# A change to a kernel

A Trainium2 kernel in raw Bass. Each change is traced through the code before it is run; then its result is given, and at the end why.

## The inputs

From the reference program:

~~~python
kernel_name = 'mk_macaron_d4_jaxref_r8_a52e1c'
~~~

The reference program's inputs, by name, type and shape:

~~~text
L0_attn_x: float32 [8, 256, 128]
L0_attn_w_qkv: float32 [128, 384]
L0_attn_w_out: float32 [128, 128]
L0_ffn_wqkv: float32 [2, 128, 1536]
L0_ffn_q_scale: float32 [2, 64]
L0_ffn_k_scale: float32 [2, 64]
L0_ffn_wo: float32 [2, 512, 128]
L0_ffn_ln_g: float32 [2, 128]
L0_ffn_ln_b: float32 [2, 128]
L0_ffn_w1: float32 [2, 128, 682]
L0_ffn_b1: float32 [2, 682]
L0_ffn_w2: float32 [2, 341, 128]
L0_ffn_b2: float32 [2, 128]
L1_attn_w_qkv: float32 [128, 384]
L1_attn_b_qkv: float32 [384]
L1_attn_w_out: float32 [128, 128]
L1_attn_b_out: float32 [128]
L1_ffn_W_fc: float32 [512, 128]
L1_ffn_W_proj: float32 [128, 512]
L2_attn_random_phases: float32 [128]
L2_attn_W_mag: float32 [128, 128]
L2_attn_b_mag: float32 [128]
L2_attn_W_q: float32 [128, 128]
L2_attn_b_q: float32 [128]
L2_attn_ln_g: float32 [512]
L2_attn_ln_b: float32 [512]
L2_attn_W1: float32 [256, 512]
L2_attn_b1: float32 [256]
L2_attn_W2: float32 [128, 256]
L2_attn_b2: float32 [128]
L2_ffn_W: float32 [128, 128]
L2_ffn_b: float32 [128]
L2_ffn_V_r: float32 [128, 32]
L2_ffn_C: float32 [128, 32]
L3_attn_gamma: float32 [128]
L3_attn_w_qkva: float32 [384, 128]
L3_ffn_ln1_g: float32 [128]
L3_ffn_ln1_b: float32 [128]
L3_ffn_ln2_g: float32 [128]
L3_ffn_ln2_b: float32 [128]
L3_ffn_mha_wq: float32 [2, 128, 16, 8]
L3_ffn_mha_bq: float32 [2, 16, 8]
L3_ffn_mha_wk: float32 [2, 128, 16, 8]
L3_ffn_mha_bk: float32 [2, 16, 8]
L3_ffn_mha_wv: float32 [2, 128, 16, 8]
L3_ffn_mha_bv: float32 [2, 16, 8]
L3_ffn_mha_wo: float32 [2, 16, 8, 128]
L3_ffn_mha_bo: float32 [2, 128]
L3_ffn_mha_rw: float32 [128, 2]
L3_ffn_mha_rb: float32 [2]
L3_ffn_ffn_rw: float32 [128, 8]
L3_ffn_ffn_rb: float32 [8]
L3_ffn_fw1: float32 [8, 128, 256]
L3_ffn_fw2: float32 [8, 256, 128]
~~~

## The kernel

This version passes the check below. Parts that the changes do not touch are left out, as marked.

~~~python
from contextlib import ExitStack
import numpy as np
import concourse.bass as bass
from concourse import mybir
F32 = mybir.dt.float32
BF16 = mybir.dt.bfloat16
U32 = mybir.dt.uint32
ALU = mybir.AluOpType
ACT = mybir.ActivationFunctionType
AXX = mybir.AxisListType.X
P = 128
BATCH, SEQ = 8, 256
TOKENS = BATCH * SEQ
CHUNK = 512
NCHUNK = TOKENS // CHUNK
PER = CHUNK // SEQ
# ... lines 17 to 20 left out
INNER = L0_HEADS * L0_DIM
# ... lines 22 to 24 left out
HEADS, KD = 16, P // 16
# ... lines 26 to 28 left out
    at, out = 0, {}
# ... lines 30 to 47 left out
PARTS, STACKS = 3, 4
# ... lines 49 to 64 left out
        self.sem, self.base = sem, base
# ... lines 66 to 69 left out
        self.eng, self.sem, self.n = eng, sem, 0
    def did(self, inst):
        inst.then_inc(self.sem, 1)
        self.n += 1
    def wait_ge(self):
        self.eng.wait_ge(self.sem, self.n)
class Arena:
    def __init__(self, whole, columns):
        self.whole, self.columns, self.used = whole, columns, 0
    def take(self, columns, rows=P):
        at = self.used
# ... lines 81 to 83 left out
    def take_bf16(self, columns, rows=P):
# ... lines 85 to 91 left out
class Kern:
    def __init__(self, nc, ctx, ins, out):
# ... lines 94 to 106 left out
        self.whole = self.sbuf("arena", [P, self.arena_n])
        self.ps = ctx.enter_context(nc.psum_tensor("ps", [P, BANKS, BANK], F32))
        self.scratch = nc.dram_tensor("scratch", (STACKS, 2 * (PARTS + 2), P, SEQ), BF16, kind="Internal").ap()
# ... lines 110 to 119 left out
    def sbuf(self, name, shape, dtype=F32):
# ... lines 121 to 132 left out
    def K(self, name):
        at, n = CONST[name]
        return self.const[:, at:at + n]
    def C(self, name):
        return self.cols[:, COL[name]:COL[name] + 1]
    def wp(self, group, name):
        at, n = W[group][name]
        return self.wt[group][:, at:at + n]
    def mm(self, o, lhsT, rhs, start=True, stop=True):
        return self.nc.tensor.matmul(o, lhsT, rhs, start=start, stop=stop, skip_group_check=True)
# ... lines 143 to 145 left out
        self.arena = k.arena()
    def sig(self, name, per):
        return self.k.flag(name, per)
    def wait_ge(self, eng, flag, n):
        if n > 0:
            eng.wait_ge(flag.sem, flag.at(n))
# ... lines 152 to 161 left out
class Norm(Stage):
    def __init__(self, k, src, dst, eps, sq, sd, scale=None, shift=None):
        super().__init__(k, "norm")
        self.src, self.dst, self.eps, self.sq, self.sd, self.scale, self.shift = src, dst, eps, sq, sd, scale, shift
        self.centered, self.squared, self.summed = self.sig("centered", NCHUNK), self.sig("squared", NCHUNK), self.sig("summed", NCHUNK)
        self.logged, self.inverted = self.sig("logged", NCHUNK), self.sig("inverted", NCHUNK)
        self.done = self.sig("done", NCHUNK)
    def sig(self, name, per):
        return self.k.flag(f"norm_{name}", per)
    def wait_done(self, eng, c):
        self.wait_ge(eng, self.done, c + 1)
    def tensor(self, eng, src_ready=None):
        k, ps = self.k, self.k.ps
        for c in range(NCHUNK + 1):
            if c < NCHUNK:
                if src_ready is not None:
                    src_ready(eng, c)
                k.mm(ps[:, 2 * c, :], k.K("center"), self.src[:, chunk(c)]).then_inc(self.centered.sem, 1)
            if c > 0:
                self.wait_ge(eng, self.squared, c)
                k.mm(ps[:, 2 * c - 1, :], k.K("mean"), self.sq[:, chunk(c - 1)]).then_inc(self.summed.sem, 1)
    def scalar(self, eng):
        k, ps, S = self.k, self.k.ps, self.k.nc.scalar
        S.preload_act_table_set("natural_log_exp_and_others")
        for c in range(NCHUNK + 1):
            if c < NCHUNK:
                self.wait_ge(eng, self.centered, c + 1)
                S.activation(self.sq[:, chunk(c)], ps[:, 2 * c, :], ACT.Square).then_inc(self.squared.sem, 1)
            if c > 0:
                sd = self.sd[:, chunk(c - 1)]
                self.wait_ge(eng, self.summed, c)
                S.activation(sd, ps[:, 2 * c - 1, :], ACT.Ln, bias=k.C(self.eps)).then_inc(self.logged.sem, 1)
                self.wait_ge(eng, self.logged, c)
                S.activation(sd, sd, ACT.Exp, scale=-0.5).then_inc(self.inverted.sem, 1)
    def vector(self, eng, ch):
        k, ps, V = self.k, self.k.ps, self.k.nc.vector
        for c in range(NCHUNK):
            self.wait_ge(eng, self.inverted, c + 1)
            d = self.dst[:, chunk(c)]
            if self.scale is None:
                h = V.tensor_tensor(d, ps[:, 2 * c, :], self.sd[:, chunk(c)], ALU.mult)
            else:
                ch.did(V.scalar_tensor_tensor(d, ps[:, 2 * c, :], k.C(self.scale), self.sd[:, chunk(c)], ALU.mult, ALU.mult))
                ch.wait_ge()
                h = V.tensor_scalar(d, d, k.C(self.shift), None, ALU.add)
# ... lines 207 to 223 left out
class L0Attend(Stage):
    GROUPS, BLOCKS, TILES = 2 * BATCH, 8, 4
    def __init__(self, k, l):
        super().__init__(k, "l0_attend")
        a = self.arena
        self.l, self.w = l, f"L0f{l}"
        self.H = [a.take(CHUNK) for _ in range(2)]
        self.tabs = [a.take(2 * SEQ).rearrange("p (t s) -> p t s", t=2) for _ in range(4)]
# ... lines 232 to 238 stand in the diff
        self.oT = [a.take(4 * SEQ).rearrange("p (j s) -> p j s", j=4) for _ in range(2)]
        self.rn = [a.take(64).rearrange("p (x m) -> p x m", x=4) for _ in range(2)]
        self.mx, self.negm, self.total, self.rinv = ([a.take(8) for _ in range(2)] for _ in range(4))
        C, N, G = NCHUNK, self.BLOCKS * NCHUNK, self.GROUPS
        self.low_shifted, self.high_shifted = self.sig("low_shifted", C), self.sig("high_shifted", C)
# ... lines 244 to 249 stand in the diff
        self.exped, self.inverted, self.scaled, self.turned, self.turn_copied = (
# ... lines 251 to 281 stand in the diff
        self.wait_ge(eng, self.normed, 4 * c)
        for half in range(2):
            for m in range(4):
                o = k.mm(k.ps[32 * m:32 * m + 32, 7, :], k.K("headsum"), self.sq[2 * m + half], start=half == 0, stop=half == 1)
        o.then_inc(self.norm_summed.sem, 1)
    def score(self, eng, G):
        k, ps, mm = self.k, self.k.ps, self.k.mm
        b, g, at = G // 2, G % 2, G // 2 % PER * SEQ
        y = self.y[b // PER % 2]
        self.wait_ge(eng, self.placed, self.BLOCKS * (b // PER) + 4)
# ... lines 292 to 295 left out
        for half in range(2):
            for j in range(4):
                rows = slice(32 * j, 32 * j + 32)
                mm(ps[:, j, 0:P], y[rows, 2 * g + half, at:at + P], y[rows, 4 + 2 * g + half, at:at + P], start=False, stop=half == 1)
        for half in range(2):
            for w in range(2):
                q0 = at + P + w * WINDOW
                for j in range(4):
                    rows = slice(32 * j, 32 * j + 32)
                    o = mm(ps[w * WINDOW:(w + 1) * WINDOW, j, P:SEQ], y[rows, 2 * g + half, q0:q0 + WINDOW], self.keys(y[rows, 4 + 2 * g + half, at:at + SEQ], w),
# ... lines 306 to 310 left out
    def turn(self, eng, q):
        k, G, p = self.k, q // 2, q % 2
        self.wait_ge(eng, self.scaled, q + 1)
        if p:
            self.wait_ge(eng, self.turn_copied, q)
        else:
            self.wait_ge(eng, self.o_copied, G)
        self.wait_ge(eng, self.added, (G - 1) // 2)
        for j in range(2):
            for t in range(2):
                o = k.nc.tensor.transpose(k.ps[:, 6, (2 * j + t) * P:(2 * j + t + 1) * P], self.prob[G % 2][:, 2 * p + j, t, :], k.K("ident"))
        o.then_inc(self.turned.sem, 1)
    def weigh(self, eng, G):
        k, mm = self.k, self.k.mm
        b, g = G // 2, G % 2
        self.wait_ge(eng, self.turn_copied, 2 * G + 2)
        self.wait_ge(eng, self.mixed, 32 * (b + 1))
        va = self.va[b % 3]
        for p in range(2):
            pt = self.probT[(2 * G + p) % 4]
            for x, (t, s0, n) in enumerate(((0, 0, P), (1, 0, WINDOW), (1, WINDOW, WINDOW))):
                for j in range(2):
                    h, at = 4 * g + 2 * p + j, p * SEQ + t * P + s0
                    o = mm(k.ps[L0_DIM * j:L0_DIM * (j + 1), 6, at:at + n], va[:, x, h * L0_DIM:(h + 1) * L0_DIM], pt[:, j, t, s0:s0 + n])
        o.then_inc(self.weighed.sem, 1)
    def sum_heads(self, eng, b):
        k = self.k
        self.wait_ge(eng, self.o_copied, min(2 * b + 3, self.GROUPS))
        for j in range(4):
            o = k.mm(k.ps[:, 6, 0:SEQ], k.wp(self.w, "wo")[:, j * P:(j + 1) * P], self.oT[b % 2][:, j, :], start=j == 0, stop=j == 3)
        o.then_inc(self.summed.sem, 1)
    def tensor(self, eng, ch):
# ... lines 343 to 393 stand in the diff
        rn = self.rn[b // PER % 2]
        if p == 0:
            self.wait_ge(eng, self.topped, G + 1)
        self.wait_ge(eng, self.turned, 2 * (G - 2) + p + 1)
        for j in (2 * p, 2 * p + 1):
            for t in range(2):
                at = 2 * j + t
# ... lines 401 to 457 stand in the diff
        self.k.nc.vector.tensor_copy(self.probT[q % 4].rearrange("p j t s -> p (j t s)"), self.k.ps[:, 6, :]).then_inc(self.turn_copied.sem, 1)
    def invert(self, eng, ch, q):
        G, at = q // 2, q % 2 * 4
        self.wait_ge(eng, self.exped, q + 1)
        self.k.nc.vector.reciprocal(self.rinv[G % 2][:, at:at + 4], self.total[G % 2][:, at:at + 4]).then_inc(self.inverted.sem, 1)
    def shift_high(self, eng, c):
        self.wait_ge(eng, self.valued, self.TILES * (c - 1))
        dv, sv = seqs(self.H[c % 2][64:P, :]), seqs(self.k.X0[64:P, chunk(c)])
        V = self.k.nc.vector
        V.memset(dv[:, :, 0:1], 0.0)
        V.tensor_copy(dv[:, :, 1:SEQ], sv[:, :, 0:SEQ - 1]).then_inc(self.high_shifted.sem, 1)
    def vector(self, eng, ch):
        k, ps, V, l = self.k, self.k.ps, self.k.nc.vector, self.l
        self.shift_high(eng, 0)
        for x, name in enumerate("qk"):
            cos, sin = k.K(f"cos_{name}"), k.K(f"sin_{name}")
            for half in range(2):
                tab, col = self.tabs[2 * x + half], k.C(f"L0_{name}s{l}_{half}")
                V.tensor_scalar(tab[:, 0, :], cos, col, None, ALU.mult)
# ... lines 477 to 484 stand in the diff
                self.wait_ge(eng, self.scored, G + 1)
                ch.did(V.tensor_reduce(self.mx[G % 2], ps[:, 0:4, 0:SEQ].rearrange("p j (t s) -> p j t s", t=2), AXX, ALU.max))
                ch.wait_ge()
                V.scalar_tensor_tensor(self.negm[G % 2].rearrange("p (j t) -> p j t", t=2), self.mx[G % 2].rearrange("p (j t) -> p j t", t=2), -1.0, rq,
                                       ALU.mult, ALU.mult).then_inc(self.topped.sem, 1)
            b = self.batch_at(G)
            if b is not None:
# ... lines 492 to 526 stand in the diff
            self.wait_ge(eng, self.spread, PER * c + b + 1)
# ... lines 528 to 538 stand in the diff
        y = self.y[c % 2]
        self.wait_ge(eng, self.rotated, 2 * z + 2)
        self.wait_ge(eng, self.scored, 4 * (c - 1))
        G.tensor_tensor(y[:, i, :], first[:, 0, :], second[:, 1, :], ALU.add).then_inc(self.placed.sem, 1)
        G.tensor_tensor(y[:, i + 1, :], second[:, 0, :], first[:, 1, :], ALU.add).then_inc(self.placed.sem, 1)
    def scale(self, eng, q):
        G, p = q // 2, q % 2
        pr = self.prob[G % 2][:, 2 * p:2 * p + 2].rearrange("p j t s -> p (j t) s")
        rinv = self.rinv[G % 2][:, 4 * p:4 * p + 4].unsqueeze(2).to_broadcast([P, 4, P])
        self.wait_ge(eng, self.inverted, q + 1)
        self.k.nc.gpsimd.tensor_tensor(pr, pr, rinv, ALU.mult).then_inc(self.scaled.sem, 1)
# ... lines 550 to 556 stand in the diff
        for b in range(BATCH):
            va = self.va[b % 3]
            self.wait_ge(eng, self.v_copied, 2 * b + 2)
            self.wait_ge(eng, self.mixed, 32 * b)
            eng.dma_start(va[0:64, 1, :], va[0:64, 2, :]).then_inc(self.mixed.sem, 16)
# ... lines 562 to 580 stand in the diff
        a = self.arena
        self.l, self.w, self.last = l, f"L0f{l}", last
        self.H2, self.N2 = a.take(TOKENS), a.take(TOKENS)
        self.norm = Norm(k, self.H2, self.N2, "eps5", a.take(TOKENS), a.take(TOKENS), f"L0_lg{l}", f"L0_lb{l}")
# ... lines 585 to 589 left out
    def tensor(self, eng, ch):
        k, ps, mm = self.k, self.k.ps, self.k.mm
        w1, w2 = k.wp(self.w, "w1"), k.wp(self.w, "w2")
# ... lines 593 to 613 left out
    def scalar(self, eng, ch):
        k, ps, S = self.k, self.k.ps, self.k.nc.scalar
# ... lines 616 to 618 left out
        for c in range(NCHUNK):
            for j, (at, n) in enumerate(HID_BLOCKS):
# ... lines 621 to 623 left out
                S.activation(self.g[j % 2][0:n, :], ps[0:n, 2 * (j % 2) + 1, :], ACT.Gelu,
                             bias=k.C(f"L0_b1{self.l}_{3 + j}")[0:n, :]).then_inc(self.gelued.sem, 1)
    def vector(self, eng, ch):
        k, ps, V = self.k, self.k.ps, self.k.nc.vector
# ... lines 628 to 630 left out
        for c in range(NCHUNK):
            cs = chunk(c)
            self.wait_ge(eng, self.down, c - 1)
            for j, (at, n) in enumerate(HID_BLOCKS):
                self.wait_ge(eng, self.gelued, 3 * c + j + 1)
                V.scalar_tensor_tensor(self.hh[c % 2][0:n, j * CHUNK:(j + 1) * CHUNK], ps[0:n, 2 * (j % 2), :],
                                       k.C(f"L0_b1{self.l}_{j}")[0:n, :], self.g[j % 2][0:n, :], ALU.add, ALU.mult).then_inc(self.gated.sem, 1)
            self.wait_ge(eng, self.down, c + 1)
            x = V.scalar_tensor_tensor(k.X0[:, cs], ps[:, 4 + c % 2, :], k.C(f"L0_b2{self.l}"), k.X0[:, cs], ALU.add, ALU.add)
# ... lines 640 to 643 left out
class L0Scan(Stage):
    def __init__(self, k):
# ... lines 646 to 652 left out
        self.projected, self.copied = self.sig("projected", 3 * NCHUNK), self.sig("copied", 2 * NCHUNK)
        self.keyed, self.added = self.sig("keyed", 2 * NCHUNK), self.sig("added", NCHUNK)
        self.weighed, self.out, self.done = self.sig("weighed", 2 * NCHUNK), self.sig("out", NCHUNK), self.sig("done", NCHUNK)
    def tensor(self, eng, ch):
        k, ps, mm = self.k, self.k.ps, self.k.mm
# ... lines 658 to 661 left out
        for i, (wn, dn) in enumerate((("kT", "dft_k1"), ("kT", "dft_k2"), ("vT", "dft_v1"), ("vT", "dft_v2"), ("qT", "dft_v1"), ("qT", "dft_v2"))):
            mm(ps[:, i // 4, (i % 4) * P:(i % 4 + 1) * P], k.wp("L0a", wn), k.K(dn))
        mm(ps[:, 1, 2 * P:3 * P], k.K("idft1"), k.wp("L0a", "out"))
        mm(ps[:, 1, 3 * P:4 * P], k.K("idft2"), k.wp("L0a", "out")).then_inc(self.folded.sem, 1)
        self.wait_ge(eng, self.fold_copied, 1)
        for c in range(NCHUNK):
            self.norm.wait_done(eng, max(c, 2))
            for i in range(6):
# ... lines 670 to 676 left out
                if i % 2 == 1:
                    m.then_inc(self.projected.sem, 1)
# ... lines 679 to 684 left out
    def scalar(self, eng, ch):
        k, ps, S = self.k, self.k.ps, self.k.nc.scalar
# ... lines 687 to 690 left out
        for c in range(NCHUNK):
            self.wait_ge(eng, self.projected, 3 * c + 1)
            S.activation(self.k1[:, chunk(c)], ps[:, 0, :], ACT.Copy).then_inc(self.copied.sem, 1)
            S.activation(self.t2[:, chunk(c)], ps[:, 1, :], ACT.Copy).then_inc(self.copied.sem, 1)
    def vector(self, eng, ch):
        k, ps, V = self.k, self.k.ps, self.k.nc.vector
# ... lines 697 to 700 left out
        for c in range(NCHUNK):
# ... lines 702 to 704 left out
            self.wait_ge(eng, self.projected, 3 * c + 2)
# ... lines 706 to 711 left out
            self.wait_ge(eng, self.projected, 3 * c + 3)
# ... lines 713 to 717 left out
        G = self.k.nc.gpsimd
# ... lines 719 to 721 left out
class Spike(Stage):
# ... lines 723 to 729 left out
        self.up, self.relued, self.squared = (self.sig(n, 4 * NCHUNK) for n in ("up", "relued", "squared"))
        self.down, self.copied = self.sig("down", NCHUNK), self.sig("copied", NCHUNK)
    def tensor(self, eng, ch):
        k, ps, mm = self.k, self.k.ps, self.k.mm
# ... lines 734 to 736 left out
        for c in range(NCHUNK):
            self.norm.wait_done(eng, max(c, 1))
            for j in range(4):
                self.wait_ge(eng, self.relued, 4 * c + j - 3)
                mm(ps[:, j, :], k.wp("L1f", "fcT")[:, j * P:(j + 1) * P], self.h[:, chunk(c)]).then_inc(self.up.sem, 1)
# ... lines 742 to 744 left out
            for j in range(4):
                self.wait_ge(eng, self.squared, 4 * c + j + 1)
                m = mm(ps[:, ob, :], k.wp("L1f", "projT")[:, j * P:(j + 1) * P], self.relu[c % 2][:, j * CHUNK:(j + 1) * CHUNK], start=j == 0, stop=j == 3)
            m.then_inc(self.down.sem, 1)
    def scalar(self, eng, ch):
        k, ps, S = self.k, self.k.ps, self.k.nc.scalar
        self.norm.scalar(eng)
        for c in range(NCHUNK):
            self.wait_ge(eng, self.down, c - 1)
            for j in range(4):
# ... lines 755 to 758 left out
                S.activation(r, r, ACT.Square).then_inc(self.squared.sem, 1)
# ... lines 760 to 762 left out
        k, V = self.k, self.k.nc.vector
# ... lines 764 to 779 left out
class SmallHeads(Stage):
    PAIRS, QUADS, LAG = HEADS // 2, HEADS // 4, 25
    STACKS, ROWS = STACKS, KD * len(SLOTS)
    def __init__(self, k, name, group, tag, members, causal):
# ... lines 784 to 787 left out
        self.whole = [a.take(TOKENS) for _ in range(self.STACKS)]
# ... lines 789 to 795 left out
        self.va = [a.take(2 * HEADS * 3 * (KD + 1)).rearrange("p (n d) -> p n d", n=2 * HEADS) for _ in range(3)]
# ... lines 797 to 805 left out
        self.scale = float(1.0 / np.sqrt(np.float32(KD)))
        self.n1 = P if causal else SEQ
        U, H = self.units, HEADS
        self.cleared, self.opened = self.sig("cleared", 1), self.sig("opened", 1)
        self.projected, self.biased, self.low = (self.sig(n, U) for n in ("projected", "biased", "low"))
        self.valued, self.v_copied = self.sig("valued", U), self.sig("v_copied", U)
# ... lines 812 to 823 left out
    def steps(self):
        for s in range(-2 * HEADS, HEADS * (self.units + 2) + 12):
            yield s, s // HEADS, s % HEADS
    def pair_at(self, s):
        g = (s - self.LAG) // 2
        return g if s % 2 and 0 <= g < self.PAIRS * self.units else None
# ... lines 830 to 839 left out
    def heads_tensor(self, eng):
        k_, ps, mm, T, U = self.k, self.k.ps, self.k.mm, self.k.nc.tensor, self.units
        for s, k, i in self.steps():
# ... lines 843 to 845 left out
            if i == 0 and self.is_unit(u):
                self.wait_ge(eng, self.biased, u)
                self.wait_ge(eng, self.v_copied, k)
# ... lines 849 to 855 left out
                o.then_inc(self.projected.sem, 1)
# ... lines 857 to 866 left out
            if i == 5 and self.is_unit(u):
                self.wait_ge(eng, self.raw_copied, u + 1)
                self.wait_ge(eng, self.mx_copied, min(k, U))
                self.wait_ge(eng, self.v_copied, min(k, U))
# ... lines 871 to 875 left out
            if i == 7 and self.is_unit(k):
# ... lines 877 to 882 left out
                o.then_inc(self.valued.sem, 1)
            if i == 9 and self.is_unit(u):
                self.wait_ge(eng, self.scaled, u + 1)
                self.wait_ge(eng, self.v_copied, min(k + 1, U))
# ... lines 887 to 892 left out
            if self.is_unit(k):
                e, q, kk = i % 2, self.q[k % self.STACKS], self.kk[k % self.STACKS]
                rows = slice(64 * e, 64 * e + self.ROWS)
# ... lines 896 to 904 left out
            if g is not None:
                u, x = g // self.PAIRS, g % self.PAIRS
                q, kk, bank = self.q[u % self.STACKS], self.kk[u % self.STACKS], 2 + 2 * (g % 2)
# ... lines 908 to 911 left out
                for t, (st, cnt, at) in enumerate(((0, SEQ, 0), (SEQ - self.n1, self.n1, SEQ))):
                    for e in range(2):
                        rows = slice(64 * e, 64 * e + self.ROWS + PARTS)
# ... lines 915 to 917 left out
            if w is not None:
# ... lines 919 to 922 left out
                if x == 0:
                    self.wait_ge(eng, self.v_copied, u + 1)
# ... lines 925 to 933 left out
    def heads_scalar(self, eng):
        k_, ps, S = self.k, self.k.ps, self.k.nc.scalar
        for s, k, i in self.steps():
# ... lines 937 to 939 left out
            if i == 0 and self.is_unit(u):
                self.wait_ge(eng, self.projected, u + 1)
# ... lines 942 to 952 left out
            if i == 7 and self.is_unit(k):
                self.wait_ge(eng, self.valued, k + 1)
# ... lines 955 to 958 left out
                self.values_scalar(k).then_inc(self.v_copied.sem, 1)
# ... lines 960 to 964 left out
            if g is not None:
                bank, both = 2 + 2 * (g % 2), SEQ + self.n1
                self.wait_ge(eng, self.shifted, g + 1)
                self.wait_ge(eng, self.weighed, (g - 4) // 2 + 1)
                S.activation(self.pt[g % 4][:, :, 0:both], ps[:, bank:bank + 2, 0:both], ACT.Exp, scale=self.scale).then_inc(self.exped.sem, 1)
# ... lines 970 to 975 left out
    def heads_vector(self, eng, ch):
        ps, V = self.k.ps, self.k.nc.vector
        for s, k, i in self.steps():
# ... lines 979 to 991 left out
            if i == 5 and self.is_unit(u):
                self.wait_ge(eng, self.turned, u + 1)
                rows = ps[:, 7, :].rearrange("p (a d) -> p a d", d=32)[:, :, 0:2 * (KD + 1)].rearrange("p a (j d) -> p a j d", j=2)
# ... lines 995 to 997 left out
                V.tensor_tensor(self.ctx.rearrange("p (a j d) -> p a j d", j=2, d=KD), rows[:, :, :, 0:KD],
                                self.rinv.unsqueeze(3).to_broadcast([P, HEADS, 2, KD]), ALU.mult).then_inc(self.scaled.sem, 1)
# ... lines 1000 to 1002 left out
    def heads_gpsimd(self, eng, ch):
        G, U = self.k.nc.gpsimd, self.units
# ... lines 1005 to 1040 left out
    def sync(self, eng):
        U = self.units
        for k in range(-2, U + 1):
# ... lines 1044 to 1051 left out
            if self.is_unit(u):
                i, turn = u % self.STACKS, u // self.STACKS
                scratch, out, stacked = self.k.scratch[i], self.parts_out[i], self.stacked[i]
                self.wait_ge(eng, self.low, u + 1)
                if turn:
                    eng.wait_ge(stacked.sem, stacked.at(16 * self.loads * turn))
                eng.dma_start(scratch[0:2 * PARTS].rearrange("a p s -> p a s"), self.parts).then_inc(out.sem, 16)
                eng.wait_ge(out.sem, out.at(16 * (turn + 1)))
# ... lines 1060 to 1065 left out
                rows = scratch.rearrange("a (r e g) s -> e (a r) (g s)", g=self.PAIRS, e=2)
# ... lines 1067 to 1083 left out
        G = self.k.nc.gpsimd
# ... lines 1085 to 1092 left out
class L1Attend(SmallHeads):
# ... lines 1094 to 1115 left out
    def context_scalar(self, eng, u):
        self.wait_ge(eng, self.summed, u - 1)
        self.k.nc.scalar.activation(self.ctxT[u % 2], self.k.ps[:, 7, 0:SEQ], ACT.Identity, bias=self.k.C("vL1_0")).then_inc(self.ctx_copied.sem, 1)
    def out_tensor(self, b):
        self.k.mm(self.k.ps[:, 7, 0:SEQ], self.k.wp("L1a", "wo"), self.ctxT[b % 2]).then_inc(self.summed.sem, 1)
    def out_vector(self, b):
        X = self.k.X[:, b * SEQ:(b + 1) * SEQ]
        self.k.nc.vector.scalar_tensor_tensor(X, self.k.ps[:, 7, 0:SEQ], self.k.C("L1_bo"), X, ALU.add, ALU.add).then_inc(self.added.sem, 1)
class L2Ffn(Stage):
# ... lines 1125 to 1133 left out
        k, ps, mm = self.k, self.k.ps, self.k.mm
# ... lines 1135 to 1144 left out
    def scalar(self, eng, ch):
        k, ps, S = self.k, self.k.ps, self.k.nc.scalar
# ... lines 1147 to 1151 left out
        for c in range(NCHUNK):
            self.wait_ge(eng, self.up, c + 1)
            S.activation(self.y[:, chunk(c)], ps[:, 2 * c, :], ACT.Identity, bias=self.half_b, scale=0.5).then_inc(self.copied.sem, 1)
    def vector(self, eng, ch):
        k, V = self.k, self.k.nc.vector
# ... lines 1157 to 1166 left out
class L2Attend(Stage):
    def __init__(self, k):
# ... lines 1169 to 1180 left out
        N = NCHUNK
# ... lines 1182 to 1187 left out
        self.centred, self.squared = self.sig("centred", 4 * N), self.sig("squared", 4 * N)
        self.hidden, self.gelued = self.sig("hidden", 2 * N), self.sig("gelued", 2 * N)
    def project(self, eng, c):
        k, ps = self.k, self.k.ps
        self.norm.wait_done(eng, c)
        self.wait_ge(eng, self.sigmoided, c)
        self.wait_ge(eng, self.biased, c)
        k.mm(ps[:, 0, :], k.wp("L2", "magT"), self.h[:, chunk(c)])
        k.mm(ps[:, 1, :], k.wp("L2", "qT"), self.h[:, chunk(c)]).then_inc(self.projected.sem, 1)
    def tensor(self, eng, ch):
        k, ps, mm = self.k, self.k.ps, self.k.mm
# ... lines 1199 to 1207 left out
        for n in range(NCHUNK + 1):
# ... lines 1209 to 1220 left out
            self.wait_ge(eng, self.squared, 4 * (c + 1))
            self.wait_ge(eng, self.rooted, c)
# ... lines 1223 to 1232 left out
            m.then_inc(self.spread.sem, 1)
# ... lines 1234 to 1245 left out
    def scalar(self, eng, ch):
        k, ps, S = self.k, self.k.ps, self.k.nc.scalar
# ... lines 1248 to 1253 left out
        for n in range(NCHUNK + 1):
            c = n - 1
            ctx = self.ctxb[c % 2]
            if n < NCHUNK:
                self.wait_ge(eng, self.projected, n + 1)
                self.wait_ge(eng, self.accumulated, n)
                S.activation(self.mag, ps[:, 0, :], ACT.Sigmoid, bias=k.C("bmag")).then_inc(self.sigmoided.sem, 1)
# ... lines 1261 to 1264 left out
            if n < NCHUNK:
                self.wait_ge(eng, self.accumulated, n + 1)
                S.activation(self.am, self.am, ACT.Sqrt, bias=k.C("eps8")).then_inc(self.am_rooted.sem, 1)
            if c >= 0:
                self.wait_ge(eng, self.summed, c)
                for i in range(4):
                    self.wait_ge(eng, self.centred, 4 * c + i + 1)
                    S.activation(self.sqb[:, i, :], ctx[:, i, :], ACT.Square).then_inc(self.squared.sem, 1)
                self.wait_ge(eng, self.summed, c + 1)
                self.wait_ge(eng, self.spread, c)
                S.activation(self.dev[0:4, :], ps[0:4, 3, 0:P], ACT.Sqrt, bias=k.C("eps5")[0:4, :], scale=0.25).then_inc(self.rooted.sem, 1)
            if n < NCHUNK:
                sines(n + 1, self.rr, self.sq, self.cq)
            if c >= 0:
                self.wait_ge(eng, self.bias_ready, 1)
                self.wait_ge(eng, self.down, c)
                for o in range(2):
                    self.wait_ge(eng, self.hidden, 2 * c + o + 1)
                    S.activation(self.hb[:, o, :], ps[:, 4 + o, :], ACT.Gelu, bias=self.bias1[:, o:o + 1]).then_inc(self.gelued.sem, 1)
    def vector(self, eng, ch):
        k, ps, V = self.k, self.k.ps, self.k.nc.vector
# ... lines 1286 to 1322 left out
        for n in range(NCHUNK + 1):
            c = n - 1
            ctx, old = self.ctxb[n % 2], self.ctxb[c % 2]
            live, hc, oc = n < NCHUNK, self.h[:, chunk(min(n, NCHUNK - 1))], self.h[:, chunk(max(c, 0))]
            if live:
                self.wait_ge(eng, self.projected, n + 1)
                V.tensor_scalar(self.pq, ps[:, 1, :], k.C("bq"), None, ALU.add).then_inc(self.biased.sem, 1)
# ... lines 1330 to 1352 left out
            if c >= 0:
                self.wait_ge(eng, self.rooted, c + 1)
                V.reciprocal(self.dev[0:4, :], self.dev[0:4, :]).then_inc(self.inverted.sem, 1)
# ... lines 1356 to 1358 left out
            if c >= 0:
                self.wait_ge(eng, self.spread, c + 1)
# ... lines 1361 to 1373 left out
            if c >= 0:
                self.wait_ge(eng, self.down, c + 1)
                V.scalar_tensor_tensor(self.total, ps[:, 6, :], k.C("L2_b2"), oc, ALU.add, ALU.add).then_inc(self.added.sem, 1)
# ... lines 1377 to 1379 left out
        G = self.k.nc.gpsimd
# ... lines 1381 to 1387 left out
class L3Scan(Stage):
    def __init__(self, k):
        super().__init__(k, "l3_scan")
        a = self.arena
        self.h, self.sq, self.sd = (a.take(TOKENS) for _ in range(3))
# ... lines 1393 to 1395 left out
        N = NCHUNK
        (self.squared, self.summed, self.rooted, self.scaled, self.projected, self.gated, self.copied, self.opened, self.held) = (self.sig(x, N) for x in (
            "squared", "summed", "rooted", "scaled", "projected", "gated", "copied", "opened", "held"))
    def tensor(self, eng, ch):
        k, ps, mm = self.k, self.k.ps, self.k.mm
        self.norm.tensor(eng)
        self.norm.wait_done(eng, 3)
        for c in range(NCHUNK):
            b = 3 * (c % 2)
            self.wait_ge(eng, self.squared, c + 1)
            self.wait_ge(eng, self.rooted, c)
            mm(ps[:, 7, :], k.K("mean"), self.sq[:, chunk(c)]).then_inc(self.summed.sem, 1)
# ... lines 1408 to 1412 left out
            m.then_inc(self.projected.sem, 1)
    def scalar(self, eng, ch):
        k, ps, S = self.k, self.k.ps, self.k.nc.scalar
        self.norm.scalar(eng)
        for c in range(NCHUNK):
            cs, b = chunk(c), 3 * (c % 2)
            self.norm.wait_done(eng, c)
            S.activation(self.sq[:, cs], self.h[:, cs], ACT.Square).then_inc(self.squared.sem, 1)
            self.wait_ge(eng, self.summed, c + 1)
            S.activation(self.sd[:, cs], ps[:, 7, :], ACT.Sqrt, scale=float(P), bias=k.C("zero")).then_inc(self.rooted.sem, 1)
            self.wait_ge(eng, self.projected, c + 1)
            S.activation(self.gate[:, cs], ps[:, b + 2, :], ACT.Sigmoid).then_inc(self.gated.sem, 1)
            S.activation(self.kv[:, cs], ps[:, b + 1, :], ACT.Copy).then_inc(self.copied.sem, 1)
    def vector(self, eng, ch):
        k, ps, V = self.k, self.k.ps, self.k.nc.vector
# ... lines 1428 to 1431 left out
        for c in range(NCHUNK):
            cs = chunk(c)
            h, sd = self.h[:, cs], self.sd[:, cs]
            self.wait_ge(eng, self.rooted, c + 1)
# ... lines 1436 to 1451 left out
class Router:
    def __init__(self, stage, n, lo, e, probs, rep, mean, small):
        self.s, self.n, self.lo, self.e, self.probs, self.rep, self.mean, self.small = stage, n, lo, e, probs, rep, mean, small
# ... lines 1455 to 1463 left out
    def scalar(self, eng):
        self.s.wait_ge(eng, self.shifted, 1)
        self.s.k.nc.scalar.activation(self.probs, self.probs, ACT.Exp).then_inc(self.exped.sem, 1)
    def vector(self, eng, ch):
        s, k, V, e, mx = self.s, self.s.k, self.s.k.nc.vector, self.e, self.small
# ... lines 1469 to 1497 left out
        mean, small, self.bop = (a.take(BATCH) for _ in range(3))
# ... lines 1499 to 1521 left out
        k, V = self.k, self.k.nc.vector
# ... lines 1523 to 1552 left out
class L3Experts(Stage):
    def __init__(self, k):
# ... lines 1555 to 1560 left out
        mean, self.small = (a.take(BATCH) for _ in range(2))
# ... lines 1562 to 1569 left out
        N = TOP_K * BATCH
# ... lines 1571 to 1574 left out
    def tensor(self, eng, ch):
        k, ps, mm = self.k, self.k.ps, self.k.mm
# ... lines 1577 to 1579 left out
        N = TOP_K * BATCH
# ... lines 1581 to 1598 left out
        k, ps, S = self.k, self.k.ps, self.k.nc.scalar
# ... lines 1600 to 1605 left out
    def vector(self, eng, ch):
        k, ps, V = self.k, self.k.ps, self.k.nc.vector
        E, N = EXPERTS, TOP_K * BATCH
# ... lines 1609 to 1657 left out
    def gpsimd(self, eng, ch):
        G = self.k.nc.gpsimd
        self.wait_ge(eng, self.rows_ready, 1)
        for n in range(TOP_K * BATCH):
            b, x = n // TOP_K, n % TOP_K
            rows = self.row_no[:, x * BATCH + b:x * BATCH + b + 1]
# ... lines 1664 to 1728 left out
                V.tensor_copy(k.ident_b[:], k.K("ident"))
# ... lines 1730 to 1881 left out
~~~

## The check

Each version is built for the chip and then run in the instruction-level simulator with its race detector on. The run must end, and the outputs must be finite and agree with the reference within bounds. A version can fail by a data race, a semaphore race, a deadlock, NaN or inf, wrong values, a read of memory that it has not written, or a refusal by the build. The simulator fills memory that was never written with NaN and refuses most reads of bytes that still belong to an earlier tile.

## Change 1, to the kernel above

~~~diff
--- before.py
+++ after.py
@@ -232,7 +232,8 @@
         self.y = [a.take(self.BLOCKS * CHUNK).rearrange("p (i s) -> p i s", i=self.BLOCKS) for _ in range(2)]
         self.prod = [a.take(2 * CHUNK).rearrange("p (t s) -> p t s", t=2) for _ in range(3)]
         self.sq = [a.take(CHUNK) for _ in range(self.BLOCKS)]
-        self.sums = self.sq[2]
+        small = self.sq[4].rearrange("p (z x m) -> p z x m", x=4, m=16)
+        self.sums, self.norms2, self.trial, self.wide = self.sq[5], small[:, 0], small[:, 1], self.sq[6:8]
         self.va = [a.take(3 * INNER).rearrange("p (x c) -> p x c", x=3) for _ in range(3)]
         self.prob = [a.take(4 * SEQ).rearrange("p (j t s) -> p j t s", j=4, t=2) for _ in range(2)]
         self.probT = [a.take(2 * SEQ).rearrange("p (j t s) -> p j t s", j=2, t=2) for _ in range(4)]
@@ -244,6 +245,7 @@
         self.projected, self.squared, self.rotated, self.placed = (self.sig(n, N) for n in ("projected", "squared", "rotated", "placed"))
         self.norm_summed, self.norm_copied, self.columned = (self.sig(n, C) for n in ("norm_summed", "norm_copied", "columned"))
         self.rooted, self.rn_ready, self.mixed = (self.sig(n, k_) for n, k_ in (("rooted", C), ("rn_ready", C), ("mixed", 32 * BATCH)))
+        self.clamped, self.logged = self.sig("clamped", C), self.sig("logged", C)
         self.widened, self.spread, self.normed = self.sig("widened", BATCH), self.sig("spread", BATCH), self.sig("normed", G)
         self.valued, self.v_copied = self.sig("valued", self.TILES * C), self.sig("v_copied", self.TILES * C)
         self.scored, self.topped, self.weighed, self.o_copied = (self.sig(n, G) for n in ("scored", "topped", "weighed", "o_copied"))
@@ -251,31 +253,40 @@
             self.sig(n, 2 * G) for n in ("exped", "inverted", "scaled", "turned", "turn_copied"))
         self.summed, self.added = self.sig("summed", BATCH), self.sig("added", BATCH)
     def steps(self):
-        for G in range(-4, self.GROUPS + 3):
-            yield G, G // 4 + 1, G % 4
+        return range(-5, self.GROUPS + 3)
+    def pair_at(self, G):
+        return G + 5 if G + 5 < 4 * NCHUNK else None
+    def value_at(self, G):
+        return G + 3 if 0 <= G + 3 < 2 * BATCH else None
+    def normed_at(self, G):
+        return (G + 1) // 4 if G % 4 == 3 and 0 <= G + 1 < self.GROUPS else None
+    def shifted_at(self, G):
+        return (G + 2) // 4 + 1 if G % 4 == 2 and (G + 2) // 4 + 1 < NCHUNK else None
+    def bank(self, G, at):
+        return 4 + (3 * (G + 5) + at) % 2
+    def read(self, eng, n):
+        self.wait_ge(eng, self.squared, min(n, self.BLOCKS * NCHUNK))
+        self.wait_ge(eng, self.rotated, min(n, self.BLOCKS * NCHUNK))
     def batch_at(self, G):
         return (G - 4) // 2 if G >= 4 and G % 2 == 0 else None
     def live(self, G):
         return 0 <= G < self.GROUPS
-    def project(self, eng, c, i):
-        k, n = self.k, self.BLOCKS * c + i
+    def project(self, eng, G, second):
+        k, z = self.k, self.pair_at(G)
+        n = 2 * z + second
+        c, i = n // self.BLOCKS, n % self.BLOCKS
         if i == 0:
             self.wait_ge(eng, self.low_shifted, c + 1)
             self.wait_ge(eng, self.high_shifted, c + 1)
-        if i < 2:
-            self.wait_ge(eng, self.v_copied, self.TILES * c - 1 + i)
-        else:
-            self.wait_ge(eng, self.squared, n - 1)
-            self.wait_ge(eng, self.rotated, n - 1)
-        k.mm(k.ps[:, 4 + i % 2, :], k.wp(self.w, "qkv")[:, i * P:(i + 1) * P], self.H[c % 2]).then_inc(self.projected.sem, 1)
-    def value(self, eng, c, m):
-        k, at = self.k, m * P
-        if m < 2:
-            self.wait_ge(eng, self.squared, self.BLOCKS * c + 7 + m)
-            self.wait_ge(eng, self.rotated, self.BLOCKS * c + 7 + m)
-        else:
-            self.wait_ge(eng, self.v_copied, self.TILES * c + m - 1)
-        k.mm(k.ps[:, 4 + m % 2, :], self.H[c % 2][:, at:at + P], k.wp(self.w, "qkv")[:, 2 * INNER:3 * INNER]).then_inc(self.valued.sem, 1)
+        self.read(eng, n - (2 if second else 0))
+        self.wait_ge(eng, self.v_copied, z - 1 if second else z - 2)
+        k.mm(k.ps[:, self.bank(G, 1 + second), :], k.wp(self.w, "qkv")[:, i * P:(i + 1) * P], self.H[c % 2]).then_inc(self.projected.sem, 1)
+    def value(self, eng, G):
+        k, v = self.k, self.value_at(G)
+        c, at = v // self.TILES, v % self.TILES * P
+        self.read(eng, 2 * (G + 4) + 1)
+        self.wait_ge(eng, self.v_copied, v - 1)
+        k.mm(k.ps[:, self.bank(G, 0), :], self.H[c % 2][:, at:at + P], k.wp(self.w, "qkv")[:, 2 * INNER:3 * INNER]).then_inc(self.valued.sem, 1)
     def norm_sums(self, eng, c):
         k = self.k
         self.wait_ge(eng, self.squared, self.BLOCKS * (c + 1))
@@ -343,51 +354,45 @@
         k, ps = self.k, self.k.ps
         if self.r < DEPTH:
             eng.wait_ge(k.loaded[self.w], 16)
-        for G, c, r in self.steps():
-            ahead = c < NCHUNK
+        for G in self.steps():
+            c = self.normed_at(G)
             if self.live(G):
                 self.score(eng, G)
             if self.batch_at(G) is not None:
                 self.sum_heads(eng, self.batch_at(G))
-            if r == 2 and ahead:
+            if c is not None:
                 self.norm_sums(eng, c)
-            if ahead and r < 2:
-                self.piece(eng, c, r, 0)
+            if self.value_at(G) is not None:
+                self.value(eng, G)
             if self.live(G - 1):
                 self.turn(eng, 2 * G - 2)
-            if ahead:
-                self.piece(eng, c, r, r < 2)
-            if ahead and r == 2:
+            if c is not None:
                 self.wait_ge(eng, self.norm_copied, c + 1)
                 for x in range(4):
                     o = k.nc.tensor.transpose(ps[:, 7, x * P:(x + 1) * P], self.sums[:, x * P:(x + 1) * P], k.K("ident"))
                 o.then_inc(self.columned.sem, 1)
-            if ahead and r == 3:
+            if self.pair_at(G) is not None:
+                self.project(eng, G, 0)
+            if self.live(G - 1):
+                self.turn(eng, 2 * G - 1)
+            if self.pair_at(G) is not None:
+                self.project(eng, G, 1)
+            if c is not None:
                 self.spread_norms(eng, c, 0)
             if self.live(G - 1):
-                self.turn(eng, 2 * G - 1)
-            if ahead:
-                self.piece(eng, c, r, 2 if r < 2 else 1)
-            if ahead and r == 3:
+                self.weigh(eng, G - 1)
+            if c is not None:
                 self.spread_norms(eng, c, 1)
-            if self.live(G - 1):
-                self.weigh(eng, G - 1)
-            if ahead and r < 2:
-                self.piece(eng, c, r, 3)
     def spread_norms(self, eng, c, b):
         k = self.k
         self.wait_ge(eng, self.widened, PER * c + b + 1)
+        self.wait_ge(eng, self.clamped, c + 1)
         self.wait_ge(eng, self.normed, 2 * (PER * c + b))
         for g in range(2):
             for t in range(2):
                 at, wide = g * SEQ + t * P, (2 * t + g) * P
-                o = k.nc.tensor.transpose(k.ps[:, 7, at:at + P], self.sq[b][:, wide:wide + P], k.K("ident"))
+                o = k.nc.tensor.transpose(k.ps[:, 7, at:at + P], self.wide[b][:, wide:wide + P], k.K("ident"))
         o.then_inc(self.spread.sem, 1)
-    def piece(self, eng, c, r, n):
-        if r < 2:
-            self.project(eng, c, 4 * r + n)
-        else:
-            self.value(eng, c, 2 * (r - 2) + n)
     def exps(self, eng, G, p):
         k, S = self.k, self.k.nc.scalar
         b, g = G // 2, G % 2
@@ -401,57 +406,61 @@
                 o = S.activation(self.prob[G % 2][:, j, t, :], k.ps[:, j, t * P:(t + 1) * P], ACT.Exp, bias=self.negm[G % 2][:, at:at + 1],
                                  scale=rn[:, 2 * (b % PER) + t, 4 * g + j:4 * g + j + 1], accum_out=self.total[G % 2][:, at:at + 1])
         o.then_inc(self.exped.sem, 1)
-    def square(self, eng, c, i):
-        n = self.BLOCKS * c + i
-        self.wait_ge(eng, self.projected, n + 1)
+    def square(self, eng, G, second):
+        n = 2 * self.pair_at(G) + second
+        c, i = n // self.BLOCKS, n % self.BLOCKS
+        self.wait_ge(eng, self.rotated, n + 1)
         self.wait_ge(eng, self.norm_summed, c)
-        self.wait_ge(eng, self.spread, PER * c)
-        self.k.nc.scalar.activation(self.sq[i], self.k.ps[:, 4 + i % 2, :], ACT.Square).then_inc(self.squared.sem, 1)
+        if i >= 4:
+            self.wait_ge(eng, self.spread, PER * c)
+        self.k.nc.scalar.activation(self.sq[i], self.k.ps[:, self.bank(G, 1 + second), :], ACT.Square).then_inc(self.squared.sem, 1)
     def shift_low(self, eng, c):
         self.wait_ge(eng, self.valued, self.TILES * (c - 1))
         shift_scalar(self.k.nc.scalar, self.k.X0[:, chunk(c)], self.H[c % 2], slice(0, CHUNK)).then_inc(self.low_shifted.sem, 1)
     def scalar(self, eng, ch):
         k, ps, S = self.k, self.k.ps, self.k.nc.scalar
+        S.preload_act_table_set("natural_log_exp_and_others")
         self.shift_low(eng, 0)
-        for G, c, r in self.steps():
-            ahead = c < NCHUNK
-            if ahead and r == 2:
+        for G in self.steps():
+            c = self.normed_at(G)
+            if c is not None:
                 self.wait_ge(eng, self.norm_summed, c + 1)
                 S.activation(self.sums, ps[:, 7, :], ACT.Copy).then_inc(self.norm_copied.sem, 1)
             if self.live(G):
                 self.exps(eng, G, 0)
-            if ahead and r < 2:
-                self.square(eng, c, 4 * r)
-                self.square(eng, c, 4 * r + 1)
+            if c is not None:
+                rn = self.rn[c % 2]
+                self.wait_ge(eng, self.clamped, c + 1)
+                S.activation(rn, self.norms2, ACT.Ln, bias=k.C("zero")).then_inc(self.logged.sem, 1)
+                self.wait_ge(eng, self.logged, c + 1)
+                S.activation(rn, rn, ACT.Exp, scale=-0.5).then_inc(self.rooted.sem, 1)
             if self.live(G):
                 self.exps(eng, G, 1)
-            if ahead and r == 2:
-                self.wait_ge(eng, self.columned, c + 1)
-                rows = ps[:, 7, :].rearrange("p (x m d) -> p x m d", x=4, m=4)[:, :, :, 0:4]
-                S.activation(self.rn[c % 2].rearrange("p x (m d) -> p x m d", m=4), rows, ACT.Sqrt, bias=k.C("zero")).then_inc(self.rooted.sem, 1)
+            if self.pair_at(G) is not None:
+                self.square(eng, G, 0)
             if self.live(G - 1):
                 b, g = (G - 1) // 2, (G - 1) % 2
                 self.wait_ge(eng, self.weighed, G)
                 self.wait_ge(eng, self.summed, b - 1)
                 S.activation(self.oT[b % 2][:, 2 * g:2 * g + 2, :], ps[:, 6, :].rearrange("p (j s) -> p j s", j=2), ACT.Copy).then_inc(self.o_copied.sem, 1)
-            if ahead and r < 2:
-                self.square(eng, c, 4 * r + 2)
-                self.square(eng, c, 4 * r + 3)
-            if r == 3 and c + 1 < NCHUNK:
-                self.shift_low(eng, c + 1)
-    def rotate(self, eng, c, i):
-        n = self.BLOCKS * c + i
+            if self.pair_at(G) is not None:
+                self.square(eng, G, 1)
+            if self.shifted_at(G) is not None:
+                self.shift_low(eng, self.shifted_at(G))
+    def rotate(self, eng, G, second):
+        n = 2 * self.pair_at(G) + second
+        i = n % self.BLOCKS
         self.wait_ge(eng, self.projected, n + 1)
-        self.wait_ge(eng, self.squared, n + 1)
         self.wait_ge(eng, self.placed, 2 * ((n - 3) // 2 + 1))
-        x = self.k.ps[:, 4 + i % 2, :].rearrange("p (b s) -> p b s", b=PER).unsqueeze(1).to_broadcast([P, 2, PER, SEQ])
+        x = self.k.ps[:, self.bank(G, 1 + second), :].rearrange("p (b s) -> p b s", b=PER).unsqueeze(1).to_broadcast([P, 2, PER, SEQ])
         tab = self.tabs[2 * (i // 4) + i % 2].unsqueeze(2).to_broadcast([P, 2, PER, SEQ])
         self.k.nc.vector.tensor_tensor(self.prod[n % 3].rearrange("p t (b s) -> p t b s", b=PER), x, tab, ALU.mult).then_inc(self.rotated.sem, 1)
-    def value_copy(self, eng, c, m):
-        b = PER * c + m // 2
-        self.wait_ge(eng, self.valued, self.TILES * c + m + 1)
+    def value_copy(self, eng, G):
+        v = self.value_at(G)
+        b = v // 2
+        self.wait_ge(eng, self.valued, v + 1)
         self.wait_ge(eng, self.weighed, 2 * (b - 2))
-        self.k.nc.vector.tensor_copy(self.va[b % 3][:, 2 * (m % 2), :], self.k.ps[:, 4 + m % 2, :]).then_inc(self.v_copied.sem, 1)
+        self.k.nc.vector.tensor_copy(self.va[b % 3][:, 2 * (v % 2), :], self.k.ps[:, self.bank(G, 0), :]).then_inc(self.v_copied.sem, 1)
     def turn_copy(self, eng, q):
         self.wait_ge(eng, self.turned, q + 1)
         self.wait_ge(eng, self.weighed, (q - 4) // 2 + 1)
@@ -477,8 +486,8 @@
                 t = V.tensor_scalar(tab[:, 1, :], sin, col, -1.0 if half else 1.0, ALU.mult, ALU.mult)
         ch.did(t)
         ch.wait_ge()
-        for G, c, r in self.steps():
-            ahead = c < NCHUNK
+        for G in self.steps():
+            c = self.normed_at(G)
             if self.live(G):
                 b, g = G // 2, G % 2
                 rq = self.rn[b // PER % 2][:, 2 * (b % PER):2 * (b % PER) + 2, 4 * g:4 * g + 4].rearrange("p t j -> p j t")
@@ -492,35 +501,41 @@
                 bs = slice(b * SEQ, (b + 1) * SEQ)
                 self.wait_ge(eng, self.summed, b + 1)
                 V.tensor_tensor(k.X0[:, bs], k.X0[:, bs], ps[:, 6, 0:SEQ], ALU.add).then_inc(self.added.sem, 1)
-            if ahead and r < 2:
-                self.read_piece(eng, c, r, 0)
             if self.live(G - 1):
                 self.turn_copy(eng, 2 * G - 2)
-            if ahead:
-                self.read_piece(eng, c, r, r < 2)
+            if self.value_at(G) is not None:
+                self.value_copy(eng, G)
+            if c is not None:
+                rows = ps[:, 7, :].rearrange("p (x m d) -> p x m d", x=4, m=4)[:, :, :, 0:4]
+                self.wait_ge(eng, self.columned, c + 1)
+                V.tensor_scalar(self.norms2.rearrange("p x (m d) -> p x m d", m=4), rows, 1e-24, None, ALU.max).then_inc(self.clamped.sem, 1)
+            if self.live(G - 1):
+                self.turn_copy(eng, 2 * G - 1)
             if self.live(G):
                 self.invert(eng, ch, 2 * G)
-            if ahead and r == 3:
-                self.norm_keys(eng, c, 0)
-            if self.live(G - 1):
-                self.turn_copy(eng, 2 * G - 1)
-            if ahead:
-                self.read_piece(eng, c, r, 2 if r < 2 else 1)
+            if c is not None:
+                self.refine(eng, ch, c)
+            if self.pair_at(G) is not None:
+                self.rotate(eng, G, 0)
             if self.live(G):
                 self.invert(eng, ch, 2 * G + 1)
-            if ahead and r < 2:
-                self.read_piece(eng, c, r, 3)
-            if ahead and r == 3:
+            if c is not None:
+                self.norm_keys(eng, c, 0)
+            if self.pair_at(G) is not None:
+                self.rotate(eng, G, 1)
+            if c is not None:
                 self.norm_keys(eng, c, 1)
-            if ahead and r == 2:
-                rn = self.rn[c % 2].rearrange("p x m -> p (x m)")
-                self.wait_ge(eng, self.rooted, c + 1)
-                ch.did(V.tensor_scalar(rn, rn, 1e-12, None, ALU.max))
-                ch.wait_ge()
-                V.reciprocal(rn, rn).then_inc(self.rn_ready.sem, 1)
-            if r == 3 and c + 1 < NCHUNK:
-                self.shift_high(eng, c + 1)
+            if self.shifted_at(G) is not None:
+                self.shift_high(eng, self.shifted_at(G))
         self.wait_ge(eng, self.rn_ready, NCHUNK)
+    def refine(self, eng, ch, c):
+        V, rn, s, t = self.k.nc.vector, self.rn[c % 2], self.norms2, self.trial
+        self.wait_ge(eng, self.rooted, c + 1)
+        ch.did(V.scalar_tensor_tensor(t, s, -0.5, rn, ALU.mult, ALU.mult))
+        ch.wait_ge()
+        ch.did(V.tensor_tensor(t, t, rn, ALU.mult))
+        ch.wait_ge()
+        V.scalar_tensor_tensor(rn, t, 1.5, rn, ALU.add, ALU.mult).then_inc(self.rn_ready.sem, 1)
     def norm_keys(self, eng, c, b):
         for g in range(2):
             kb = self.y[c % 2][:, 4 + 2 * g:6 + 2 * g, b * SEQ:(b + 1) * SEQ]
@@ -528,11 +543,6 @@
             self.wait_ge(eng, self.placed, self.BLOCKS * (c + 1))
             sp = self.k.ps[:, 7, g * SEQ:(g + 1) * SEQ].unsqueeze(1).to_broadcast([P, 2, SEQ])
             self.k.nc.vector.tensor_tensor(kb, kb, sp, ALU.mult).then_inc(self.normed.sem, 1)
-    def read_piece(self, eng, c, r, n):
-        if r < 2:
-            self.rotate(eng, c, 4 * r + n)
-        else:
-            self.value_copy(eng, c, 2 * (r - 2) + n)
     def place(self, eng, z):
         G, c, i = self.k.nc.gpsimd, z // 4, 2 * (z % 4)
         first, second = self.prod[(2 * z) % 3], self.prod[(2 * z + 1) % 3]
@@ -550,7 +560,7 @@
     def widen(self, eng, c, b):
         self.wait_ge(eng, self.rn_ready, c + 1)
         self.wait_ge(eng, self.norm_summed, c + 1)
-        wide = self.sq[b].rearrange("p (t h d) -> p t h d", t=2, d=32)
+        wide = self.wide[b].rearrange("p (t h d) -> p t h d", t=2, d=32)
         rk = self.rn[c % 2][:, 2 * b:2 * b + 2, 8:16].unsqueeze(3).to_broadcast([P, 2, 8, 32])
         self.k.nc.gpsimd.tensor_copy(wide, rk).then_inc(self.widened.sem, 1)
     def sync(self, eng):
@@ -562,19 +572,17 @@
             eng.dma_start(va[64:P, 1, :], va[64:P, 0, :]).then_inc(self.mixed.sem, 16)
         self.wait_ge(eng, self.mixed, 32 * BATCH)
     def gpsimd(self, eng, ch):
-        for G, c, r in self.steps():
-            ahead = c < NCHUNK
-            if ahead and r == 3:
+        for G in self.steps():
+            c = self.normed_at(G)
+            if self.live(G):
+                self.scale(eng, 2 * G)
+            if c is not None:
                 self.widen(eng, c, 0)
                 self.widen(eng, c, 1)
-            if ahead and r < 2:
-                self.place(eng, 4 * c + 2 * r)
-            if self.live(G):
-                self.scale(eng, 2 * G)
-            if ahead and r < 2:
-                self.place(eng, 4 * c + 2 * r + 1)
             if self.live(G):
                 self.scale(eng, 2 * G + 1)
+            if self.pair_at(G) is not None:
+                self.place(eng, self.pair_at(G))
 class L0Glu(Stage):
     def __init__(self, k, l, last):
         super().__init__(k, "l0_glu")
~~~

### Trace

1. The hunks in order.
 - Init: `sums` moves to `sq[5]`, `small = sq[4]` is cut into `norms2` and `trial`, and `wide` becomes `sq[6:8]`.
 - Flags: `clamped` and `logged` are added, 4 counts each.
 - Helpers: `steps` runs -5..18, with `pair_at`, `value_at`, `normed_at`, `shifted_at`, `bank` and `read`. `project` and `value` are rewritten on banks 4 and 5.
 - `tensor`: new order. `spread_norms` reads `self.wide` and also waits for `clamped`; `piece` goes.
 - `square` waits for `rotated`, and `rotate` no longer waits for `squared`. `scalar` replaces Sqrt with Ln then Exp.
 - `vector` clamps bank 7 into `norms2`, then calls `refine`. `read_piece` goes.
 - `widen` writes `self.wide`; `gpsimd` is reordered.

2. Does every index occur once? `pair_at` gives z = 0..15 at G = -5..10, so n = 0..31. `value_at` gives v = 0..15 at G = -3..12. `normed_at` gives c = 0..3 at G = -1, 3, 7, 11. `shifted_at` gives 1, 2, 3 at G = -2, 2, 6, while chunk 0 is shifted before the loop. Totals are 32 for `projected`, `squared` and `rotated`, 16 for `valued`, and 4 for `clamped`, `logged`, `rooted` and `rn_ready`. All match the `sig` sizes.

3. Are banks 4 and 5 safe? Slot s = 3(G+5)+at, and the bank is its parity, so the last use of a bank is slot s-2.
 - First project (at 1): slot s-2 is the second project of pair z-1, which needs count 2z. `read(n)` with n = 2z gives it. The value three slots further back in G-1 (s-4) has v = z-3, covered by `v_copied >= z-2`.
 - Second project: s-2 is the value of the same step, v = z-2, covered by `v_copied >= z-1`. s-4 is n = 2z-2, covered by `read(2z-1)`.
 - Value: s-2 is n = 2(G+4), covered by `read(2*(G+4)+1)`; s-6 is value v-2, covered by `v_copied >= v-1`.
 Trips: G = -5 waits for nothing. G = 3 has z = 8 and v = 6: value wants 15, first project 16, second 15 plus 7 copies. G = 12 wants min(33,32) = 32, and slot s-4 was n = 31, so 32 is right. The "three slots" wording above should say s-4 is three slots before the same step's value; the counts stand.

4. Can ACT and DVE meet in one of these banks? The Trainium skill's PSUM page says reads against reads in one bank and quadrant collide. `rotate` waits for `projected` n+1 and `square` waits for `rotated` n+1, so DVE goes first and ACT second. The next PE write waits for both counts. The removed `squared` wait is replaced by this reversed order.

5. Do the reused `sq` buffers collide? `sums` (`sq[5]`) is written after `norm_summed >= c+1`, when PE has read all of `sq`. `norms2` is written after `columned`, and `wide` after `rn_ready` and `norm_summed`. The next chunk's squares with i >= 4 wait for `spread >= 2c`. The chain Ln, `refine`, `rn_ready`, `widen`, `spread` ends all reads of `sq[4]` and `sq[5]` before that. Squares with i < 4 touch only `sq[0..3]`, whose reader is `norm_sums`, and they wait for `norm_summed >= c`. Dropping the `spread` wait for them is covered.

6. Bank 7: `norm_sums` waits for `normed >= 4c`. Columned transposes wait for `norm_copied`. The reader of those is now the DVE clamp, and `spread_norms` waits for `clamped >= c+1` before overwriting. The second spread waits for `normed >= 4c+2`. Every handover is ordered.

7. `refine` and `rn`. Ln writes `rn` after `clamped`; Exp in place waits for `logged`; `refine` waits for `rooted`. Both intermediate DVE operations go through `ch.did` and `ch.wait_ge`, which matters because the Trainium skill's VectorE page says the drain does not make same-engine read-after-write safe. Does the next step's `rq` read see the new `rn`? It follows a wait for `scored`; the waits inside `score` are partly left out. The printed `placed` wait for the whole chunk does not itself order `rn_ready`, but `norm_keys` on DVE waits for `spread`, which follows `widened` and `rn_ready`, so DVE has already passed a wait behind the write. Chunk c uses `rn[c%2]` while G = 4c-1 still serves `rn[(c-1)%2]`.

8. Values and shapes: `small[:, 0]` is [P,4,16], matching `rn`; the PSUM view is [P,4,4,4] on both sides. With r near s^-1/2, t = -0.5·s·r·r and r(t+1.5) is a Newton step. A clamp at 1e-24 equals the old clamp of the root at 1e-12; there r = 1e12 and the products stay in range. Operands are legal: one PSUM input for the clamp, SBUF for the rest. `Norm` already uses Square, Ln and Exp with the preloaded set.

9. Is there a cycle at G = 4c-1, say 3? PE: score, sums, value, turn 4, columned, project, turn 5, project, spread 0, weigh, spread 1. ACT copies sums first, so columned can run. DVE clamps after turn copy 4 and the value copy, both already issued by PE. ACT then gives `rooted`; DVE, having copied turn 5 and inverted 6, runs `refine`. Gpsimd's `scale(6)` needs only `inverted` 7, then widens. PE's second project needs only step 2's squares and this step's value copy, so it reaches spread 0. DVE passes `rotate` 0 and invert 7, which needs ACT's second exps; ACT issues these before any square. `norm_keys` 0 sees spread 0, and `rotate` 1 needs `placed` 2z from step 2. Weigh and spread 1 follow. No loop closes. Startup G = -1 drops the live parts and is easier.

10. H and V buffers. The shift at G = 4c-2 for chunk c+1 wants 4c values, whose last was issued at G = 4c-4. Project of that chunk begins at 4c-1 and waits for both shift flags. `value_copy` wants `weighed` 2(b-2), at most the weigh of step G-1. For G = 12, b = 7 wants 10, already reachable.

11. `prod` has three buffers: n = 2z needs `placed` 2(z-1) and n = 2z+1 needs 2z, which the unchanged formula gives. `place(z)` at G = 4c-5 wants `scored` 4(c-1), issued by PE at that step's start.

12. No fault follows. The riskiest new access is the square of the next chunk into the `sq` buffers that now hold `norms2`, `sums` and `wide`; `self.wait_ge(eng, self.spread, PER * c)` under `if i >= 4` closes it. What remains open is the left-out flag bookkeeping for two new names. The forecast is a pass.

Verdict before the run: it passes the check (chance of passing: 84 in 100).

### Result

The version passed the check. It also gave the right result on a Trainium2 chip.

## Why change 1 passed

A near version read memory that it had not written, or went out of bounds:

~~~text
RuntimeError: Attempt to read data for sbuf tensor arena (id: 24) accessed memory that's uninitialized
~~~

From that version to this one:

~~~diff
--- before.py
+++ after.py
@@ -260,5 +260,5 @@
         return G + 3 if 0 <= G + 3 < 2 * BATCH else None
     def normed_at(self, G):
-        return (G + 1) // 4 if G % 4 == 3 and G + 1 < self.GROUPS else None
+        return (G + 1) // 4 if G % 4 == 3 and 0 <= G + 1 < self.GROUPS else None
     def shifted_at(self, G):
         return (G + 2) // 4 + 1 if G % 4 == 2 and (G + 2) // 4 + 1 < NCHUNK else None
@@ -478,7 +478,4 @@
     def vector(self, eng, ch):
         k, ps, V, l = self.k, self.k.ps, self.k.nc.vector, self.l
-        if self.r == 0:
-            ch.did(V.memset(k.whole[:, 1024:4096], 0.0))
-            ch.wait_ge()
         self.shift_high(eng, 0)
         for x, name in enumerate("qk"):
~~~

The easiest break is the early start: `steps` now begins at -5. In Python, -5 % 4 is 3, so `G % 4 == 3` holds there, and (G + 1) // 4 is -1. The lower bound in `0 <= G + 1 < self.GROUPS` turns that trip into None, so normalisation runs only for c = 0 to 3, at G = -1, 3, 7 and 11.

The near version has `G + 1 < self.GROUPS` alone and gets c = -1 at G = -5. `wait_ge` emits a wait only under `if n > 0`, so `norm_sums` waits for squared 8 * 0 = 0 and normed 4 * -1: neither wait exists. Its matmuls read `self.sq[2 * m + half]` when no `square` has run. Other steps for c = -1 are unguarded too: `Ln` on `norms2`, with clamped >= 0, and the `widen` read of `rn`. The message names only the arena, so it does not say which of these reads was refused; all of them come from the trip with c = -1. The other difference, the `V.memset` that only the near version has, writes and reads nothing, so it cannot be the refused read.

The deciding rule is the check's: a version can fail by a read of memory that it has not written.

For real chunks, the two PSUM readers keep apart because `square` waits for `rotated`, and the `spread` wait under `i >= 4` protects the reused `sq` buffers.

The trace in hindsight. The forecast was right. Steps 3 to 6 decided it: banks 4 and 5, reader order, buffer reuse and bank 7 recount correctly. Step 2 lists the right G for `normed_at`, but never tests G = -5 against its lower bound, the line the near run shows to matter.

Step 3, "G = -5 waits for nothing", is false: `project` with i == 0 waits for `low_shifted` and `high_shifted` to reach 1. Only its bank waits are absent.

Step 7, "The printed `placed` wait for the whole chunk", is false: `self.BLOCKS * (b // PER) + 4` covers four of the chunk's eight blocks. The ordering through `norm_keys` still holds.

Steps 7 and 12 left open hidden waits in `score` and flag bookkeeping; the pass shows no failure there.

To carry over. When a software-pipelined loop is given an earlier start, evaluate each index helper at the first negative trips with Python's modulo and floor division, and check that a negative chunk cannot pass waits that vanish at counts of zero or below.
